# A change to a kernel

A Trainium2 kernel in raw Bass. Each change is traced through the code before it is run; then its result is given, and at the end why.

## The inputs

From the reference program:

~~~python
kernel_name = 'mk_xattn_ffn_d2_seqx_r8_79aa1a'
~~~

The reference program's inputs, by name, type and shape:

~~~text
x: float32 [32, 128, 128]
ctx_1024: float32 [32, 128, 128]
mask_Bx1xSxS2_ik0: int32 [32, 1, 128, 128]
L0_xattn_Wqkv: float32 [384, 128]
L0_xattn_Wout: float32 [128, 128]
L0_xattn_b_out: float32 [128]
L0_xattn_Wgate: float32 [128, 128]
L0_xattn_b_gate: float32 [128]
L0_xattn_gamma: float32 [128]
L0_xattn_beta: float32 [128]
L0_ffn_wqkv: float32 [2, 128, 1536]
L0_ffn_q_scale: float32 [2, 64]
L0_ffn_k_scale: float32 [2, 64]
L0_ffn_wo: float32 [2, 512, 128]
L0_ffn_ln_g: float32 [2, 128]
L0_ffn_ln_b: float32 [2, 128]
L0_ffn_w1: float32 [2, 128, 682]
L0_ffn_b1: float32 [2, 682]
L0_ffn_w2: float32 [2, 341, 128]
L0_ffn_b2: float32 [2, 128]
L1_xattn_Wq: float32 [128, 128]
L1_xattn_bq: float32 [128]
L1_xattn_Wk: float32 [128, 128]
L1_xattn_bk: float32 [128]
L1_xattn_Wv: float32 [128, 128]
L1_xattn_bv: float32 [128]
L1_xattn_Wo: float32 [128, 128]
L1_xattn_bo: float32 [128]
L1_ffn_gate_w: float32 [128, 8]
L1_ffn_gate_b: float32 [8]
L1_ffn_sw1: float32 [128, 128]
L1_ffn_sb1: float32 [128]
L1_ffn_sw2: float32 [128, 128]
L1_ffn_sb2: float32 [128]
L1_ffn_w1: float32 [8, 128, 128]
L1_ffn_b1: float32 [8, 128]
L1_ffn_w2: float32 [8, 128, 128]
L1_ffn_b2: float32 [8, 128]
~~~

## The kernel

This version passes the check below. Parts that the changes do not touch are left out, as marked.

~~~python
from contextlib import ExitStack
import concourse.bass as bass
import numpy as np
from concourse import mybir
F32 = mybir.dt.float32
BF16 = mybir.dt.bfloat16
I32 = mybir.dt.int32
U32 = mybir.dt.uint32
ALU = mybir.AluOpType
ACT = mybir.ActivationFunctionType
AX = mybir.AxisListType
P = 128
NSEQ = 32
PAIRS = NSEQ // 2
GROUP = 4
STEPS = NSEQ // GROUP // 2
NH, ND = 16, 8
WH, WD = 8, 64
SLOT = 64
LAYERS = 2
HID = 341
CHUNKS = [(0, 128), (128, 128), (256, HID - 256)]
EXPERTS = 8
EPS = 1e-5
MASKED = -1e9
CF = {}
# ... lines 27 to 31 left out
CF_COLS = _at
CB = {}
_at = 0
for _name, _n in (("ident", P), ("bias", 3 * P), ("band", P), ("band_t", P), ("pick_n", NH * P), ("pick_w", WH * P)):
    CB[_name] = slice(_at, _at + _n)
    _at += _n
CB_COLS = _at
def settle(eng, passed):
    eng.sem_inc(passed, 1)
class Chain:
    def __init__(self, eng, sem, step, per_step):
        self.eng, self.sem, self.base, self.per_step, self.n = eng, sem, step * per_step, per_step, 0
    def tag(self, ins):
        ins.then_inc(self.sem, 1)
        self.n += 1
    def wait(self):
        self.eng.wait_ge(self.sem, self.base + self.n)
    def end(self):
        assert self.n == self.per_step, (self.n, self.per_step)
def slot_head(slot):
    return 8 * (slot // 8) + 2 * (slot % 4) + slot % 8 // 4
def within(p, count):
    return not isinstance(p, int) or 0 <= p < count
def wait_of(eng, sem, p, per_step, k):
    if not isinstance(p, int) or p >= 0:
        eng.wait_ge(sem, p * per_step + k)
def run_steps(eng, step, count, ahead, behind):
    for it in range(-ahead, behind):
        step(it)
    with eng.Fori(behind, count - ahead) as it:
        step(it)
    for it in range(count - ahead, count + behind):
        step(it)
def narrow_stage(nc, g, first):
    tag = "n1_" if first else "n2_"
    with ExitStack() as ctx:
        def sb(name, shape, dt):
            return ctx.enter_context(nc.sbuf_tensor(tag + name, shape, dt))
        def ps(name, shape, dt):
            return ctx.enter_context(nc.psum_tensor(tag + name, shape, dt))
        used = []
        def sem(name):
            used.append(nc.alloc_semaphore(tag + name))
            return used[-1]
# ... lines 76 to 78 left out
        bias3 = cb[:, CB["bias"]].rearrange("p (t k) -> p t k", t=3)
        pick = cb[0:2 * NH, CB["pick_n"]].rearrange("p (h k) -> p h k", h=NH)
        w = g["w_n1"] if first else g["w_n2"]
        wqkv, wout = w[:, 0:3 * P], w[:, 3 * P:4 * P]
        NORMS = 2 if first else 1
# ... lines 84 to 93 left out
        rest2 = [sb(f"rest2{u}", [P, 2 * P], F32) for u in range(2)]
        stack = [sb(f"stack{u}", [P, 2, NH, SLOT], BF16) for u in range(2)]
        qT = [sb(f"qT{u}", [P, NH // 2, P], BF16) for u in range(2)]
        kT = [sb(f"kT{u}", [P, NH // 2, P], BF16) for u in range(2)]
        v_next = [sb(f"v_next{u}", [P, P], F32) for u in range(2)]
        vaug = [sb(f"vaug{u}", [P, NH, 32], F32) for u in range(2)]
        negmax = [sb(f"negmax{u}", [P, NH], F32) for u in range(2)]
        negrest = [sb(f"negrest{u}", [P, NH], F32) for u in range(2)]
        shift = [sb(f"shift{u}", [P, 2, NH], BF16) for u in range(2)]
        shiftT = [sb(f"shiftT{u}", [2 * NH, P], BF16) for u in range(2)]
        prob = [sb(f"prob{u}", [P, NH, P], F32) for u in range(2)]
        oT = [sb(f"oT{u}", [P, 4, P], F32) for u in range(2)]
        rsum = [sb(f"rsum{u}", [P, NH], F32) for u in range(2)]
        att = [sb(f"att{u}", [P, P], F32) for u in range(2)]
        attT = [sb(f"attT{u}", [P, P], F32) for u in range(2)]
# ... lines 109 to 115 left out
        z_rstd = sb("z_rstd", [P, 2], F32)
        front = [ps(f"front{u}", [P, 512], F32) for u in range(2)]
        tile = [ps(f"tile{u}", [P, 1024], F32) for u in range(2)]
        obank = [ps(f"obank{u}", [P, 512], F32) for u in range(2)]
        stats_ready, rstd_ready = sem("stats_ready"), sem("rstd_ready")
        z_ready, ctx_ready = sem("z_ready"), sem("ctx_ready")
        zT_ready, xT_ready, qkv_ready, v_ready = sem("zT_ready"), sem("xT_ready"), sem("qkv_ready"), sem("v_ready")
        rot_ready, split_ready, vaug_ready = sem("rot_ready"), sem("split_ready"), sem("vaug_ready")
        stackT_ready, qT_ready, kT_ready = sem("stackT_ready"), sem("qT_ready"), sem("kT_ready")
        scores_ready, max_done = sem("scores_ready"), sem("max_done")
        shift_ready, shiftT_psum, shiftT_ready = sem("shift_ready"), sem("shiftT_psum"), sem("shiftT_ready")
        shifted_ready, exp_done, pv_ready = sem("shifted_ready"), sem("exp_done"), sem("pv_ready")
        oT_ready, o_ready, att_ready = sem("oT_ready"), sem("o_ready"), sem("att_ready")
# ... lines 129 to 135 left out
        def heads(ap, n=4):
            return ap.unsqueeze(1).broadcast_to([P, n, P])
# ... lines 138 to 141 left out
        def _(dve):
# ... lines 143 to 185 left out
            def normed(p):
                dve.wait_ge(rstd_ready, p * NORMS + NORMS)
                wait_of(dve, zT_ready, p - 1, 2, 2)
                source = xn_all if first else x_all
                for u in range(2):
                    dve.tensor_scalar(z_in[u][:, 0, :], source[:, 2 * p + u, :], mv[:, u, 0, 0:1],
                                      rstd[:, 2 * u:2 * u + 1], ALU.subtract, ALU.mult).then_inc(z_ready, 1)
            def rotate(p):
                ch = Chain(dve, dve_rot, p, 4 if first else 2)
                if first and isinstance(p, int) and p == 0:
                    dve.wait_ge(g["tables_loaded"], g["tables_count"])
                for u in range(2):
                    dve.wait_ge(v_ready, p * 2 + u + 1)
                    wait_of(dve, split_ready, p - 1, 2, u + 1)
                    qk = front[u][:, 0:2 * P]
                    if first:
                        ch.tag(dve.tensor_tensor(rot[u][:, :], qk, cf[:, CF["rope_c"]], ALU.mult))
                        ch.tag(dve.tensor_tensor(
                            rot_b[u][:, :].rearrange("p (h t r) -> p h t r", t=2, r=4),
                            qk.rearrange("p (h t r) -> p h t r", t=2, r=4)[:, :, ::-1, :],
                            cf[:, CF["rope_s"]].rearrange("p (h t r) -> p h t r", t=2, r=4), ALU.mult))
                        ch.wait()
                        dve.tensor_tensor(rot[u][:, :], rot[u][:, :], rot_b[u][:, :],
                                          ALU.add).then_inc(rot_ready, 1)
                    else:
                        ch.tag(dve.tensor_tensor(rot[u][:, :], qk, g["row_n2"][:, 0:2 * P], ALU.add))
                        ch.wait()
                        dve.tensor_scalar(rot[u][:, 0:P], rot[u][:, 0:P], g["q_scale"][:, 2 * p + u, :], None,
                                          ALU.mult).then_inc(rot_ready, 1)
                ch.end()
            def row_max(p, c, u):
                dve.wait_ge(scores_ready, p * 4 + 2 * c + u + 1)
                dve.tensor_reduce(negmax[u][:, 8 * c:8 * c + 8], tile[u][:, :].rearrange("p (h k) -> p h k", h=8),
                                  AX.X, ALU.max, negate=True).then_inc(max_done, 1)
            def shifts(p):
                ch = Chain(dve, dve_shift, p, 4)
                dve.wait_ge(max_done, p * 4 + 4)
                for u in range(2):
                    ch.tag(dve.tensor_copy(shift[u][:, 0, :], negmax[u][:, :]))
                ch.wait()
                for u in range(2):
                    ch.tag(dve.tensor_tensor(negrest[u][:, :], negmax[u][:, :], shift[u][:, 0, :], ALU.subtract))
                ch.wait()
                for u in range(2):
                    dve.tensor_copy(shift[u][:, 1, :], negrest[u][:, :]).then_inc(shift_ready, 1)
                for u in range(2):
                    dve.wait_ge(shiftT_psum, p * 2 + u + 1)
                    dve.tensor_copy(shiftT[u][:, :],
                                    tile[u][0:2 * NH, 0:64].bitcast(BF16)).then_inc(shiftT_ready, 1)
                ch.end()
            def divide(p, u, ch):
                dve.wait_ge(o_ready, p * 2 + u + 1)
                o = obank[u][:, :].rearrange("p (h r) -> p h r", r=32)
                ch.tag(dve.reciprocal(rsum[u][:, :], o[:, :, ND]))
                ch.wait()
                dve.tensor_tensor(att[u][:, :].rearrange("p (h r) -> p h r", r=ND), o[:, :, 0:ND],
                                  rsum[u][:, :].unsqueeze(2).broadcast_to([P, NH, ND]),
                                  ALU.mult).then_inc(att_ready, 1)
            def add_to_x(p, ch):
                for u in range(2):
                    xb = x_all[:, 2 * p + u, :]
                    if first:
                        xn = xn_all[:, 2 * p + u, :]
                        dve.wait_ge(gate_ready, p * 2 + u + 1)
                        ch.tag(dve.tensor_tensor(with_out[u][:, :], obank[u][:, 256:384], g["row_n1"][:, 0:P],
                                                 ALU.add))
                        ch.wait()
                        ch.tag(dve.tensor_tensor(mix[u][:, 0, :], with_out[u][:, :], xn, ALU.subtract))
                        ch.wait()
                        ch.tag(dve.scalar_tensor_tensor(out=mix[u][:, 1, :], in0=gate[u][:, :], scalar=1.0,
                                                        in1=mix[u][:, 0, :], op0=ALU.add, op1=ALU.mult))
                        ch.wait()
                        ch.tag(dve.scalar_tensor_tensor(out=mix[u][:, 2, :], in0=mix[u][:, 1, :], scalar=0.5,
                                                        in1=xn, op0=ALU.mult, op1=ALU.add))
                        ch.wait()
                        dve.tensor_tensor(xb, xb, mix[u][:, 2, :], ALU.add).then_inc(x_done, 1)
                    else:
                        dve.wait_ge(ao_ready, p * 2 + u + 1)
                        ch.tag(dve.tensor_tensor(mix[u][:, 0, :], obank[u][:, P:2 * P], g["row_n2"][:, 3 * P:4 * P],
                                                 ALU.add))
                        ch.wait()
                        dve.tensor_tensor(xb, xb, mix[u][:, 0, :], ALU.add).then_inc(x_done, 1)
            def z_norm_stats(p):
                ch = Chain(dve, dve_z, p, 1)
                dve.wait_ge(x_done, p * 2 + 2)
                settle(dve, g["passed"])
                for u in range(2):
                    last = dve.bn_stats(z_stats[:, u, :], x_all[:, 2 * p + u, :])
                ch.tag(last)
                ch.wait()
                settle(dve, g["passed"])
                for u in range(2):
# ... lines 278 to 280 left out
            def z_normed(p):
                dve.wait_ge(z_rstd_ready, p + 1)
                for u in range(2):
                    dve.tensor_scalar(z_all[:, 2 * p + u, :], x_all[:, 2 * p + u, :], z_mv[:, u, 0:1],
                                      z_rstd[:, u:u + 1], ALU.subtract, ALU.mult)
            def step(it):
# ... lines 287 to 290 left out
                if within(attend, PAIRS):
                    for u in range(2):
                        dve.wait_ge(stackT_ready, attend * 2 + u + 1)
                        dve.tensor_copy(qT[u][:, :, :].rearrange("p h q -> p (h q)"),
                                        tile[u][:, 0:512].bitcast(BF16)).then_inc(qT_ready, 1)
                if within(after, PAIRS):
                    ch_out = Chain(dve, dve_out, after, 10 if first else 4)
# ... lines 298 to 321 left out
        def _(pool):
# ... lines 323 to 335 left out
            def cast(out, src):
                return pool.tensor_scalar(out, src, 1.0, 0.0, ALU.mult, ALU.add)
            def inverse_deviation(p, n, ch):
                pool.wait_ge(stats_ready, p * NORMS + n + 1)
                settle(pool, g["passed"])
                of = slice(0, 2 if first else 1)
                ch.tag(pool.tensor_scalar(pairs(var_eps)[:, :, of], mv[:, :, of, 1], EPS, 1.0, ALU.add, ALU.mult))
                ch.wait()
                pool.tensor_tensor(pairs(rstd)[:, :, of], pairs(var_eps)[:, :, of], pairs(minus_half)[:, :, of],
                                   ALU.pow).then_inc(rstd_ready, 1)
            def split(p, u, ch):
# ... lines 347 to 349 left out
                def slots(which, a, b, step=1):
                    v = stack[u][:, which, :, 0:6 * ND].rearrange("p h (s r) -> p h s r", r=ND)
                    return v[:, :, a:b:step, :]
                def part(buf, which, n):
                    v = buf[u][:, which * P:(which + 1) * P].rearrange("p (h r) -> p h r", r=ND)
                    return v.unsqueeze(2).broadcast_to([P, NH, n, ND])
                both = lambda s: stack[u][:, :, :, s * ND:(s + 1) * ND]
                whole = lambda buf: buf[u][:, :].rearrange("p (a h r) -> p a h r", a=2, r=ND)
# ... lines 358 to 372 left out
            def z_inverse_deviation(p):
                ch = Chain(pool, pool_z, p, 1)
                pool.wait_ge(z_stats_ready, p + 1)
                settle(pool, g["passed"])
                ch.tag(pool.tensor_scalar(z_var_eps[:, :], z_mv[:, :, 1], EPS, 1.0, ALU.add, ALU.mult))
                ch.wait()
                pool.tensor_tensor(z_rstd[:, :], z_var_eps[:, :], minus_half[:, 0:2], ALU.pow).then_inc(
                    z_rstd_ready, 1)
                ch.end()
            def step(it):
                norm, project = it + 2, it + 1
                if within(it, PAIRS):
                    for u in range(2):
                        pool.wait_ge(v_ready, it * 2 + u + 1)
                        wait_of(pool, pv_ready, it - 1, 2, u + 1)
                        settle(pool, g["passed"])
# ... lines 389 to 411 left out
        def _(act):
            if first:
                act.wait_ge(g["tables_loaded"], g["tables_count"])
            def step(it):
                norm, project, after = it + 2, it + 1, it - 1
                if within(it, PAIRS):
                    for u in range(2):
                        act.wait_ge(stackT_ready, it * 2 + u + 1)
                        act.activation(kT[u][:, :, :].rearrange("p h k -> p (h k)"),
                                       tile[u][:, 512:1024].bitcast(BF16), ACT.Copy).then_inc(kT_ready, 1)
                if within(project, PAIRS):
                    for u in range(2):
                        act.wait_ge(zT_ready, project * 2 + u + 1)
                        zT = front[u][:, 0:2 * P]
                        out = xT[u][:, :, :].rearrange("p s t -> p (s t)")
                        if first:
# ... lines 428 to 431 left out
                    for u in range(2):
                        act.wait_ge(qkv_ready, project * 2 + u + 1)
                        wait_of(act, vaug_ready, project - 1, 2, u + 1)
                        act.activation(v_next[u][:, :], front[u][:, 2 * P:3 * P], ACT.Copy).then_inc(v_ready, 1)
                if within(norm, PAIRS) and not first:
                    wait_of(act, zT_ready, norm - 1, 2, 2)
# ... lines 438 to 452 left out
                if within(it, PAIRS):
                    for c in range(2):
                        for u in range(2):
                            act.wait_ge(shifted_ready, it * 4 + 2 * c + u + 1)
                            act.activation(prob[u][:, 8 * c:8 * c + 8, :].rearrange("p h q -> p (h q)"),
                                           tile[u][:, :], ACT.Exp).then_inc(exp_done, 1)
                    for u in range(2):
                        act.wait_ge(pv_ready, it * 2 + u + 1)
# ... lines 461 to 464 left out
        def _(pe):
            if first:
                pe.wait_ge(g["tables_loaded"], g["tables_count"])
                pe.wait_ge(g["set_up"], 3)
            def stack_pair(u, h):
                rows = slice(SLOT * (h % 2), SLOT * (h % 2) + SLOT)
                return qT[u][rows, h // 2, :], kT[u][rows, h // 2, :]
            def transpose_stack(p, u):
                pe.wait_ge(split_ready, p * 2 + u + 1)
                wait_of(pe, exp_done, p - 1, 4, 2 + u + 1)
                for which in range(2):
                    into = tile[u][:, 512 * which:512 * which + 512].bitcast(BF16)
                    for pair in range(NH // 2):
                        last = pe.transpose(into[:, pair * P:(pair + 1) * P],
                                            stack[u][:, which, 2 * pair:2 * pair + 2, :]
                                            .rearrange("p h s -> p (h s)"), identb)
                last.then_inc(stackT_ready, 1)
            def transpose_inputs(p, u):
                pe.wait_ge(z_ready, p * 2 + u + 1)
                pe.wait_ge(ctx_ready, p * 2 + u + 1)
                wait_of(pe, rot_ready, p - 1, 2, u + 1)
                pe.transpose(front[u][:, 0:P], z_in[u][:, 0, :], ident)
                pe.transpose(front[u][:, P:2 * P], z_in[u][:, 1, :], ident).then_inc(zT_ready, 1)
            def project_inputs(p, u):
                pe.wait_ge(xT_ready, p * 2 + u + 1)
                for which, at in ((0, 0), (1, P), (1, 2 * P)):
                    last = pe.matmul(front[u][:, at:at + P], xT[u][:, which, :], wqkv[:, at:at + P], start=True,
                                     stop=True)
                last.then_inc(qkv_ready, 1)
            def scores(p, u, c):
                if c == 0:
                    pe.wait_ge(qT_ready, p * 2 + u + 1)
                    pe.wait_ge(kT_ready, p * 2 + u + 1)
                else:
                    pe.wait_ge(max_done, p * 4 + u + 1)
                for half in range(2):
                    if not first:
                        pe.matmul(tile[u][:, 512 * half:512 * half + 512], identb,
                                  heads(g["neg_mask"][:, 2 * p + u, :]), start=True, stop=False,
                                  skip_group_check=True)
                for j in range(8):
                    slot = 4 * (j % 2) + j // 2
                    q, k = stack_pair(u, slot_head(8 * c + slot))
                    last = pe.matmul(tile[u][:, P * slot:P * (slot + 1)], q, k, start=first, stop=True,
                                     skip_group_check=True)
                last.then_inc(scores_ready, 1)
            def shifted_scores(p, u, c):
                if c == 0:
                    pe.wait_ge(shiftT_ready, p * 2 + u + 1)
                else:
                    pe.wait_ge(exp_done, p * 4 + u + 1)
                for half in range(2):
                    bank = tile[u][:, 512 * half:512 * half + 512]
                    if first:
                        for t in range(3):
                            pe.matmul(bank, identb, heads(bias3[:, t, :]), start=(t == 0), stop=False,
                                      skip_group_check=True)
                    else:
                        pe.matmul(bank, identb, heads(g["neg_maskT"][:, 2 * p + u, :]), start=True, stop=False,
                                  skip_group_check=True)
                for j in range(8):
                    slot = 4 * (j % 2) + j // 2
                    q, k = stack_pair(u, slot_head(8 * c + slot))
                    pe.matmul(tile[u][:, P * slot:P * (slot + 1)], k, q, start=False, stop=False,
                              skip_group_check=True)
                for slot in range(8):
                    last = pe.matmul(tile[u][:, P * slot:P * (slot + 1)], pick[:, 8 * c + slot, :],
                                     shiftT[u][:, :], start=False, stop=True, skip_group_check=True)
                last.then_inc(shifted_ready, 1)
            def values(p, u, c):
                if c == 0:
                    pe.wait_ge(vaug_ready, p * 2 + u + 1)
                    wait_of(pe, x_done, p - 1, 2, u + 1)
                else:
                    pe.wait_ge(exp_done, p * 4 + 2 + u + 1)
                for h in range(8 * c, 8 * c + 8):
                    row = 32 * (h % 4)
                    slot = 8 * c + 4 * (h % 2) + h % 8 // 2
                    last = pe.matmul(obank[u][row:row + 32, P * (h // 4):P * (h // 4) + P], vaug[u][:, h, :],
                                     prob[u][:, slot, :], start=True, stop=True)
                return last
            def turn_back(p, u):
                pe.wait_ge(oT_ready, p * 2 + u + 1)
                for n in range(4):
                    last = pe.transpose(obank[u][:, n * P:(n + 1) * P], oT[u][:, n, :], ident)
                last.then_inc(o_ready, 1)
            def transpose_attended(p, u):
                pe.wait_ge(att_ready, p * 2 + u + 1)
                pe.transpose(obank[u][:, 0:P], att[u][:, :], ident).then_inc(attT_psum, 1)
            def project_attended(p, u):
                pe.wait_ge(attT_ready, p * 2 + u + 1)
                if first:
                    pe.matmul(obank[u][:, 2 * P:3 * P], attT[u][:, :], wout, start=True, stop=True)
                    pe.matmul(obank[u][:, P:2 * P], wout, attT[u][:, :], start=True,
                              stop=True).then_inc(ao_ready, 1)
                else:
                    pe.matmul(obank[u][:, P:2 * P], attT[u][:, :], wout, start=True,
                              stop=True).then_inc(ao_ready, 1)
            def project_gate(p, u):
                pe.wait_ge(aoT_ready, p * 2 + u + 1)
                pe.matmul(obank[u][:, 384:512], g["ones_row"][0:1, :], g["row_n1"][0:1, P:2 * P], start=True,
                          stop=False)
                pe.matmul(obank[u][:, 384:512], aoT[u][:, :], w[:, 4 * P:5 * P], start=False,
                          stop=True).then_inc(gate_psum, 1)
            def step(it):
                project, after = it + 1, it - 1
                is_now, is_next, is_last = within(it, PAIRS), within(project, PAIRS), within(after, PAIRS)
                if is_now:
                    for u in range(2):
                        transpose_stack(it, u)
                if is_next:
                    for u in range(2):
                        transpose_inputs(project, u)
                for u in range(2):
                    if is_last:
                        turn_back(after, u)
                    if is_now:
                        scores(it, u, 0)
                if is_now:
                    scores(it, 0, 1)
                if is_next:
                    project_inputs(project, 0)
                    if first:
                        project_inputs(project, 1)
                if is_now:
                    scores(it, 1, 1)
                if is_last:
                    for u in range(2):
                        transpose_attended(after, u)
                if is_next and not first:
                    project_inputs(project, 1)
                if is_last:
                    for u in range(2):
                        project_attended(after, u)
                if is_last and first:
                    for u in range(2):
                        project_gate(after, u)
                if is_now:
                    for u in range(2):
                        pe.wait_ge(shift_ready, it * 2 + u + 1)
                        pe.transpose(tile[u][0:2 * NH, 0:64].bitcast(BF16),
                                     shift[u][:, :, :].rearrange("p t h -> p (t h)"), identb).then_inc(shiftT_psum, 1)
                    for u in range(2):
                        shifted_scores(it, u, 0)
                    for u in range(2):
                        shifted_scores(it, u, 1)
                        values(it, u, 0)
                    for u in range(2):
                        values(it, u, 1).then_inc(pv_ready, 1)
            run_steps(pe, step, PAIRS, 2, 1)
    nc.clear_and_free_semaphores(used)
    nc.all_engine_barrier()
def mask_stage(nc, g):
    N = 2 * GROUP
    with ExitStack() as ctx:
        row_max = ctx.enter_context(nc.sbuf_tensor("mk_row_max", [P, NSEQ], F32))
        mask = ctx.enter_context(nc.sbuf_tensor("mk_mask", [P, NSEQ, P], I32))
        turned = [ctx.enter_context(nc.psum_tensor(f"mk_turned{k}", [P, 512], F32)) for k in range(NSEQ // N)]
        mask_loaded = [ctx.enter_context(nc.semaphore(f"mk_mask_loaded{k}")) for k in range(NSEQ // N)]
        neg_mask_ready = ctx.enter_context(nc.semaphore("mk_neg_mask_ready"))
        row_max_ready = ctx.enter_context(nc.semaphore("mk_row_max_ready"))
        turned_ready = ctx.enter_context(nc.semaphore("mk_turned_ready"))
        block = ctx.enter_context(nc.Block())
        parts = [slice(N * k, N * (k + 1)) for k in range(NSEQ // N)]
        @block.sync
        def _(sp):
            for k, seqs in enumerate(parts):
                sp.dma_start(mask[:, seqs, :], g["d_mask"][seqs, 0, :, :].rearrange("b q k -> q b k")
                             ).then_inc(mask_loaded[k], 16)
        @block.vector
        def _(dve):
            for k, seqs in enumerate(parts):
                dve.wait_ge(mask_loaded[k], 16)
                dve.tensor_scalar(g["neg_mask"][:, seqs, :], mask[:, seqs, :], 0.0, MASKED, ALU.is_equal,
                                  ALU.mult).then_inc(neg_mask_ready, 1)
            for k, seqs in enumerate(parts):
                dve.wait_ge(neg_mask_ready, k + 1)
                dve.tensor_reduce(row_max[:, seqs], g["neg_mask"][:, seqs, :], AX.X, ALU.max).then_inc(
                    row_max_ready, 1)
            dve.wait_ge(row_max_ready, NSEQ // N)
            dve.tensor_scalar(g["q_scale"][:, :, 0], row_max[:, :], 0.0, float(ND) ** -0.5, ALU.is_equal, ALU.mult)
        @block.tensor
        def _(pe):
            for k, seqs in enumerate(parts):
                pe.wait_ge(neg_mask_ready, k + 1)
                for n in range(N):
                    last = pe.transpose(turned[k][:, :].bitcast(BF16)[:, n * P:(n + 1) * P],
                                        g["neg_mask"][:, N * k + n, :], g["cb"][:, CB["ident"]])
                last.then_inc(turned_ready, 1)
        @block.scalar
        def _(act):
            for k, seqs in enumerate(parts):
                act.wait_ge(turned_ready, k + 1)
                act.activation(g["neg_maskT"][:, seqs, :].rearrange("p n q -> p (n q)"),
                               turned[k][:, :].bitcast(BF16), ACT.Copy)
WIDE_SEMS = ["wqkv_loaded", "wo_loaded", "gain_loaded", "tables_ready", "dve_rot", "pool_norm", "zc_ready",
             "raw_ready", "square_ready", "norm2_ready", "half_turn_ready", "inv_norm_ready", "rot_ready",
             "scores_ready", "max_ready", "exp_done", "inv_sum_ready", "prob_ready", "probT_psum", "first_probT_ready",
             "second_probT_ready",
             "pv_ready", "out_ready", "z_done", "edge_ready", "zT_ready", "hT_ready", "qk_ready", "v_psum", "v_ready", "v_taken",
             "qkT_psum", "qkT_ready", "attT_ready"]
def load_wide_weights(sp, g, s, one):
    sp.dma_start(g["wqkv"][:, :], g["d_wqkv"][one, :, :].rearrange("a p n -> p (a n)")).then_inc(s["wqkv_loaded"], 16)
    sp.dma_start(g["wo"][:, :, :], g["d_wo"][one, :, :].rearrange("a (c p) n -> p (a c) n", p=P)).then_inc(
        s["wo_loaded"], 16)
    for k, name in enumerate(("d_qs", "d_ks")):
        sp.dma_start(g["qk_gain"][:, k, :], g[name][one, :].broadcast_to([P, WD])).then_inc(s["gain_loaded"], 16)
def wide_stage(nc, g, layer, s, glu):
    with ExitStack() as ctx:
        def sb(name, shape, dt):
            return ctx.enter_context(nc.sbuf_tensor("w_" + name, shape, dt))
        def ps(name, shape, dt):
            return ctx.enter_context(nc.psum_tensor("w_" + name, shape, dt))
# ... lines 678 to 680 left out
        IN = WH * WD
# ... lines 682 to 703 left out
        v_bank = ps("v_bank", [P, IN], F32)
        tile = [ps(f"tile{u}", [P, 1024], F32) for u in range(2)]
        obank = ps("obank", [P, 512], F32)
        block = ctx.enter_context(nc.Block())
        n0 = layer * PAIRS
        def wait(eng, name, p, per_step, k):
            if not isinstance(p, int) or p >= 0:
                eng.wait_ge(s[name], (n0 + p) * per_step + k)
        @block.sync
        def _(sp):
            load_glu_weights(sp, g, glu, bass.ds(layer, 1))
            for k in range(3):
                wait(sp, "z_done", PAIRS // 4 * (k + 1) - 1, 2, 2)
                load_before(sp, g, k, glu["before_rest" if k else "before_first"])
        @block.vector
        def _(dve):
# ... lines 720 to 730 left out
            def norms_and_cosines(p, u, ch):
                wait(dve, "raw_ready", p, 2, u + 1)
                wait(dve, "qkT_psum", p - 1, 2, u + 1)
                for a in range(2):
                    by_head = lambda buf: buf[u][:, a * IN:(a + 1) * IN].rearrange("p (h r) -> p h r", h=WH)
                    last = dve.tensor_tensor(by_head(rot), by_head(raw),
                                             rot_c[:, a, :].unsqueeze(1).broadcast_to([P, WH, WD]), ALU.mult)
                ch.tag(last)
            def squared_norms(p, u):
                wait(dve, "square_ready", p, 2, u + 1)
                dve.tensor_reduce(norm2[u][:, :], square[u][:, :].rearrange("p (h r) -> p h r", r=WD), AX.X,
                                  ALU.add).then_inc(s["norm2_ready"], 1)
            def add_sines(p, u, ch):
                wait(dve, "half_turn_ready", p, 2, u + 1)
                ch.wait()
                ch.tag(dve.tensor_tensor(rot[u][:, :], rot[u][:, :], half_turn[u][:, :], ALU.add))
            def normalise(p, u, ch):
                ch.wait()
                wait(dve, "inv_norm_ready", p, 2, u + 1)
                by_head = rot[u][:, :].rearrange("p (h r) -> p h r", r=WD)
                dve.tensor_tensor(by_head, by_head, inv_norm[u][:, :].unsqueeze(2).broadcast_to([P, 2 * WH, WD]),
                                  ALU.mult).then_inc(s["rot_ready"], 1)
            def row_max(p, u):
                wait(dve, "scores_ready", p, 2, u + 1)
                dve.tensor_reduce(negmax[u][:, :], tile[u][:, :].rearrange("p (h k) -> p h k", h=WH), AX.X,
                                  ALU.max, negate=True).then_inc(s["max_ready"], 1)
            def divide(p, u):
                for half in range(2):
                    slots = slice(4 * half, 4 * half + 4)
                    wait(dve, "exp_done", p, 4, 2 * u + half + 1)
                    dve.reciprocal(inv_sum[u][:, slots], row_sum[u][:, slots]).then_inc(s["inv_sum_ready"], 1)
                    wait(dve, "inv_sum_ready", p, 4, 2 * u + half + 1)
                    dve.tensor_tensor(prob[u][:, slots, :], prob[u][:, slots, :],
                                      inv_sum[u][:, slots].unsqueeze(2).broadcast_to([P, 4, P]),
                                      ALU.mult).then_inc(s["prob_ready"], 1)
            def take_first_probT(p):
                wait(dve, "probT_psum", p, 2, 1)
                dve.tensor_copy(probT[0][:, :, :].rearrange("p h q -> p (h q)"), tile[0][:, :]).then_inc(
                    s["first_probT_ready"], 1)
            def add_to_z(p, u):
                wait(dve, "out_ready", p, 2, u + 1)
                zb = z_all[:, 2 * p + u, :]
                dve.tensor_tensor(zb, zb, obank[:, 0:P], ALU.add).then_inc(s["z_done"], 1)
# ... lines 774 to 805 left out
        def _(pool):
            pool.wait_ge(s["tables_ready"], layer + 1)
            settle(pool, g["passed"])
            def half_turns(p, u):
                wait(pool, "raw_ready", p, 2, u + 1)
                for a in range(2):
                    for t in range(2):
                        half = lambda buf, t: buf[u][:, a * IN:(a + 1) * IN].rearrange(
                            "p (h t r) -> p h t r", h=WH, t=2)[:, :, t, :]
                        table = rot_s[:, a, t * WD // 2:(t + 1) * WD // 2].unsqueeze(1).broadcast_to(
                            [P, WH, WD // 2])
                        last = pool.tensor_tensor(half(half_turn, t), half(raw, 1 - t), table, ALU.mult)
                last.then_inc(s["half_turn_ready"], 1)
            def take_values(p, u):
                wait(pool, "v_ready", p, 2, u + 1)
                wait(pool, "pv_ready", p - 1, 2, u + 1)
                settle(pool, g["passed"])
                pool.tensor_scalar(value[u][:, :, :].rearrange("p h r -> p (h r)"), v_next[u][:, :], 1.0, 0.0,
                                   ALU.mult, ALU.add).then_inc(s["v_taken"], 1)
            def inverse_norms(p, u, ch):
                wait(pool, "norm2_ready", p, 2, u + 1)
                settle(pool, g["passed"])
                ch.tag(pool.tensor_scalar(clipped[u][:, :], norm2[u][:, :], 1e-24, 1.0, ALU.max, ALU.mult))
                ch.wait()
                pool.tensor_tensor(inv_norm[u][:, :], clipped[u][:, :], g["minus_half"][:, 0:2 * WH],
                                   ALU.pow).then_inc(s["inv_norm_ready"], 1)
# ... lines 832 to 851 left out
        def _(act):
            act.wait_ge(s["edge_ready"], 2 * layer + 2)
            settle(act, g["passed"])
            def copy_z(p, u):
                act.activation(zc[u][:, :], z_all[:, 2 * p + u, :], ACT.Copy).then_inc(s["zc_ready"], 1)
            def shift_tokens(p, u):
                wait(act, "zT_ready", p, 1, 1)
                at = P * u
                act.activation(hT[u][0:WD, :], v_bank[0:WD, at:at + P], ACT.Copy)
                act.activation(hT[u][WD:P, 1:P], v_bank[WD:P, at:at + P - 1], ACT.Copy).then_inc(s["hT_ready"], 1)
            def take_qk(p, u):
                wait(act, "qk_ready", p, 2, u + 1)
                wait(act, "rot_ready", p - 1, 2, u + 1)
                act.activation(raw[u][:, :], qk_bank[:, :], ACT.Copy).then_inc(s["raw_ready"], 1)
                act.activation(square[u][:, :], qk_bank[:, :], ACT.Square).then_inc(s["square_ready"], 1)
            def take_v(p, u):
                wait(act, "v_psum", p, 2, u + 1)
                wait(act, "v_taken", p - 1, 2, u + 1)
                act.activation(v_next[u][:, :], v_bank[:, :], ACT.Copy).then_inc(s["v_ready"], 1)
            def take_qkT(p, u):
                wait(act, "qkT_psum", p, 2, u + 1)
                act.activation(qkT[u][:, :, :].rearrange("p h k -> p (h k)"), tile[u][:, :],
                               ACT.Copy).then_inc(s["qkT_ready"], 1)
            def exponentials(p, u, half):
                wait(act, "max_ready", p, 2, u + 1)
                for slot in range(4 * half, 4 * half + 4):
                    last = act.activation(prob[u][:, slot, :], tile[u][:, slot * P:(slot + 1) * P], ACT.Exp,
                                          bias=negmax[u][:, slot:slot + 1], accum_out=row_sum[u][:, slot:slot + 1])
                last.then_inc(s["exp_done"], 1)
            def take_second_probT(p):
                wait(act, "probT_psum", p, 2, 2)
                act.activation(probT[1][:, :, :].rearrange("p h q -> p (h q)"), tile[1][:, :], ACT.Copy).then_inc(
                    s["second_probT_ready"], 1)
            def take_attT(p, u):
                wait(act, "pv_ready", p, 2, u + 1)
                act.activation(attT[u][:, :, :].rearrange("p c q -> p (c q)"), obank[:, :],
                               ACT.Copy).then_inc(s["attT_ready"], 1)
# ... lines 889 to 924 left out
        def _(pe):
# ... lines 926 to 928 left out
            def transpose_z(p):
                wait(pe, "v_ready", p - 1, 2, 2)
                for u in range(2):
                    wait(pe, "zc_ready", p, 2, u + 1)
                    last = pe.transpose(v_bank[:, u * P:(u + 1) * P], zc[u][:, :], ident)
                last.then_inc(s["zT_ready"], 1)
            def project_qkv(p, u):
# ... lines 936 to 938 left out
                else:
                    wait(pe, "square_ready", p, 2, 1)
                    wait(pe, "v_ready", p, 2, 1)
                for half in range(2):
                    last = pe.matmul(qk_bank[:, 512 * half:512 * half + 512], hT[u][:, :],
# ... lines 944 to 947 left out
            def transpose_qk(p, u):
                wait(pe, "rot_ready", p, 2, u + 1)
                wait(pe, ("first_probT_ready", "second_probT_ready")[u], p - 1, 1, 1)
                for j in range(WH):
                    last = pe.transpose(tile[u][:, j * P:(j + 1) * P], rot[u][:, j * P:(j + 1) * P], ident)
                last.then_inc(s["qkT_psum"], 1)
            def scores(p, u):
                wait(pe, "qkT_ready", p, 2, u + 1)
                for half in range(2):
                    bank = tile[u][:, 512 * half:512 * half + 512]
                    pe.matmul(bank, identb, band.unsqueeze(1).broadcast_to([P, 4, P]), start=True, stop=False,
                              skip_group_check=True)
                for j in range(8):
                    slot = 4 * (j % 2) + j // 2
                    h = slot_head(slot)
                    rows = slice(WD * (h % 2), WD * (h % 2) + WD)
                    last = pe.matmul(tile[u][:, P * slot:P * (slot + 1)], qkT[u][rows, h // 2, :],
                                     qkT[u][rows, WH // 2 + h // 2, :], start=False, stop=True,
                                     skip_group_check=True)
                last.then_inc(s["scores_ready"], 1)
            def transpose_prob(p, u):
                for slot in range(WH):
                    if slot % 4 == 0:
                        wait(pe, "prob_ready", p, 4, 2 * u + slot // 4 + 1)
                    last = pe.transpose(tile[u][:, slot * P:(slot + 1) * P], prob[u][:, slot, :], ident)
                last.then_inc(s["probT_psum"], 1)
            def times_values(p, u):
                wait(pe, ("first_probT_ready", "second_probT_ready")[u], p, 1, 1)
                wait(pe, "v_taken", p, 2, u + 1)
                if u == 0:
                    wait(pe, "z_done", p - 1, 2, 2)
                else:
                    wait(pe, "z_done", p, 2, 1)
                for h in range(WH):
                    row, at = WD * (h % 2), P * (h // 2)
                    last = pe.matmul(obank[row:row + WD, at:at + P], value[u][:, h, :],
                                     probT[u][:, 4 * (h % 2) + h // 2, :], start=True, stop=True)
                last.then_inc(s["pv_ready"], 1)
            def project_attended(p, u):
                wait(pe, "attT_ready", p, 2, u + 1)
                for c in range(4):
                    last = pe.matmul(obank[:, 0:P], attT[u][:, c, :], wo[:, c, :], start=(c == 0), stop=(c == 3))
                last.then_inc(s["out_ready"], 1)
# ... lines 991 to 1020 left out
GLU_SEMS = ["before_first", "before_rest", "w1_loaded", "w2_loaded", "b1_loaded", "ln_loaded",
# ... lines 1022 to 1036 left out
def load_before(sp, g, k, sem):
    seqs = slice(NSEQ // 4 * k, NSEQ // 4 * (k + 1))
    sp.dma_start(g["before"][1:P, seqs, :], g["z"][0:P - 1, seqs, WD:P]).then_inc(sem, 16)
def glu_stage(nc, g, layer, s, wide):
    with ExitStack() as ctx:
        def sb(name, shape, dt):
            return ctx.enter_context(nc.sbuf_tensor("m_" + name, shape, dt))
        def ps(name, shape, dt):
            return ctx.enter_context(nc.psum_tensor("m_" + name, shape, dt))
        z_all, cf = g["z"], g["cf"]
        ident = cf[:, CF["ident"]]
        N = GROUP * P
        LAST = CHUNKS[2][1]
        w1, w2, b1, ln, before = g["glu_w1"], g["glu_w2"], g["glu_b1"], g["glu_ln"], g["before"]
# ... lines 1051 to 1064 left out
        def wait(eng, name, p, per_step, k):
            if not isinstance(p, int) or p >= 0:
                eng.wait_ge(s[name], (n0 + p) * per_step + k)
        def chunk_before(eng, name, p, i):
            if not isinstance(p, int) or p > 0 or i >= 2:
                eng.wait_ge(s[name], (n0 + p) * 6 + i - 1)
        @block.sync
        def _(sp):
            load_before(sp, g, 3, s["before_rest"])
            load_wide_weights(sp, g, wide, slice(LAYERS - 1, LAYERS))
# ... lines 1075 to 1092 left out
            def normed(p, u):
                wait(dve, "rstd_ready", p, 2, u + 1)
                wait(dve, "turn_ready", p - 1, 2, u + 1)
                for j in range(GROUP):
                    b = 2 * GROUP * p + (GROUP * u + j)
                    dve.tensor_scalar(hn[u][:, j, 0:WD], z_all[:, b, 0:WD], mv[u][:, j, 0:1], rstd[u][:, j:j + 1],
                                      ALU.subtract, ALU.mult)
                    last = dve.tensor_scalar(hn[u][:, j, WD:P], before[:, b, :], mv[u][:, j, 0:1],
                                             rstd[u][:, j:j + 1], ALU.subtract, ALU.mult)
                last.then_inc(s["hn_ready"], 1)
            def take_hT(p, u):
                if isinstance(p, int) and p == 0 and u == 0:
                    dve.wait_ge(s["ln_loaded"], 32 * layer + 32)
                wait(dve, "turn_ready", p, 2, u + 1)
                wait(dve, "lin_ready", p - 1, 6, 3 * u + 3)
                dve.tensor_scalar(hT[u][:, :], turn[u][:, :], ln[:, 0:1], ln[:, 1:2], ALU.mult,
                                  ALU.add).then_inc(s["hT_ready"], 1)
            def gate_chunk(p, i):
                u, c, rows = i // 3, i % 3, CHUNKS[i % 3][1]
                if isinstance(p, int) and p == 0 and i == 0:
                    dve.wait_ge(s["b1_loaded"], 96 * layer + 96)
                    dve.wait_ge(s["one_row"], 2 * layer + 2)
                wait(dve, "lin_ready", p, 6, i + 1)
                wait(dve, "gel_ready", p, 6, i + 1)
                wait(dve, "y_ready", p - 1, 2, u + 1)
                dve.scalar_tensor_tensor(out=gated[u][c][0:rows, :], in0=lin[i % 2][0:rows, :],
                                         scalar=b1[0:rows, 0, c:c + 1], in1=gel[i % 2][0:rows, :],
                                         op0=ALU.add, op1=ALU.mult).then_inc(s["gated_ready"], 1)
            def add_to_z(p, u):
                wait(dve, "y_ready", p, 2, u + 1)
                zs = z_all[:, bass.ds(2 * GROUP * p + GROUP * u, GROUP), :]
                dve.tensor_tensor(zs, zs, y[u][:, :, :], ALU.add).then_inc(s["z_done"], 1)
# ... lines 1125 to 1175 left out
            def step(it):
                for i in range(6):
                    c, rows = i % 3, CHUNKS[i % 3][1]
                    wait(act, "gate_ready", it, 6, i + 1)
                    chunk_before(act, "gated_ready", it, i)
                    act.activation(gel[i % 2][0:rows, :], gate[i % 2][0:rows, :], ACT.Gelu,
                                   bias=b1[0:rows, 1, c:c + 1]).then_inc(s["gel_ready"], 1)
# ... lines 1183 to 1187 left out
            def turn_tile(p, u):
                wait(pe, "hn_ready", p, 2, u + 1)
                wait(pe, "hT_ready", p - 1, 2, u + 1)
                for j in range(GROUP):
                    last = pe.transpose(turn[u][:, j * P:(j + 1) * P], hn[u][:, j, :], ident)
                last.then_inc(s["turn_ready"], 1)
            def project_chunk(p, i):
                u, c, (at, rows) = i // 3, i % 3, CHUNKS[i % 3]
                if isinstance(p, int) and p == 0 and i == 0:
                    pe.wait_ge(s["w1_loaded"], 16 * layer + 16)
                wait(pe, "hT_ready", p, 2, u + 1)
                chunk_before(pe, "gel_ready", p, i)
                pe.matmul(gate[i % 2][0:rows, :], w1[:, HID + at:HID + at + rows], hT[u][:, :], start=True,
                          stop=True).then_inc(s["gate_ready"], 1)
                chunk_before(pe, "gated_ready", p, i)
                pe.matmul(lin[i % 2][0:rows, :], w1[:, at:at + rows], hT[u][:, :], start=True,
                          stop=True).then_inc(s["lin_ready"], 1)
            def project_back(p, u):
                if isinstance(p, int) and p == 0 and u == 0:
                    pe.wait_ge(s["w2_loaded"], 64 * layer + 64)
                wait(pe, "gated_ready", p, 6, 3 * u + 3)
                wait(pe, "z_done", p - 1, 2, u + 1)
                for j in range(GROUP):
                    for c, (at, rows) in enumerate(CHUNKS):
                        rows = rows + 1 if c == 2 else rows
                        last = pe.matmul(y[u][:, j, :], gated[u][c][0:rows, j * P:(j + 1) * P], w2[0:rows, c, :],
                                         start=(c == 0), stop=(c == 2))
                last.then_inc(s["y_ready"], 1)
# ... lines 1216 to 1234 left out
def expert_stage(nc, g, out):
    with ExitStack() as ctx:
        def sb(name, shape, dt):
            return ctx.enter_context(nc.sbuf_tensor("x_" + name, shape, dt))
        def ps(name, shape, dt):
            return ctx.enter_context(nc.psum_tensor("x_" + name, shape, dt))
        def sem(name):
            return ctx.enter_context(nc.semaphore("x_" + name))
        x_all, z_all, cf = g["x"], g["z"], g["cf"]
        ident, iota = cf[:, CF["ident"]], cf[:, CF["iota"]]
        N = GROUP * P
        E, ALL = EXPERTS, EXPERTS + 1
        TILES = NSEQ // GROUP
        HALF = NSEQ // 2
        LAG = 2
# ... lines 1250 to 1341 left out
        def _(pool):
            pool.memset(weight[:, :, E:ALL], 1.0).then_inc(shared_one, 1)
        @block.sync
        def _(sp):
            with sp.Fori(0, TILES) as t:
                sp.wait_ge(y_used, t * ALL + ALL + 3)
                of = bass.ds(GROUP * t, GROUP)
                sp.dma_start(out[of, :, :].rearrange("b t d -> t b d"), x_all[:, of, :]).then_inc(stored, 16)
            sp.wait_ge(stored, 16 * TILES)
# ... lines 1351 to 1375 left out
            def route(i):
                half = i // (TILES // 2)
                pe.wait_ge(zT_ready, i + 1)
                for n in range(GROUP * i, GROUP * (i + 1)):
                    at = E * (n - HALF * half)
                    last = pe.matmul(y[half][:, at // P, at % P:at % P + E], zT_all[:, n, :], g["e_gate_w"][:, :],
                                     start=True, stop=True)
                if i % (TILES // 2) == TILES // 2 - 1:
                    last.then_inc(logits_ready, 1)
# ... lines 1385 to 1402 left out
            def hidden(t, e):
                pe.matmul(hid[e % 3][:, :], w1[:, e, :], zT_all[:, bass.ds(GROUP * t, GROUP), :], start=True,
                          stop=True).then_inc(hid_ready, 1)
            def project(t, e):
                pe.wait_ge(hg_ready, t * ALL + e + 1)
                pe.wait_ge(y_used, t * ALL + e + 1)
                if e == E:
                    pe.wait_ge(weightT_ready, t + 1)
                for j in range(GROUP):
                    if e == E:
                        pe.matmul(y[e % 3][:, j, :], weightT[:, j, :], b2[:, :], start=True, stop=False)
                    last = pe.matmul(y[e % 3][:, j, :], hg[e % 3][:, j * P:(j + 1) * P], w2[:, e, :],
                                     start=(e < E), stop=True)
                last.then_inc(y_ready, 1)
            def step(t):
                for e in range(ALL):
                    if within(t, TILES):
                        hidden(t, e)
                    if e >= LAG:
                        if within(t, TILES):
                            project(t, e - LAG)
                    elif within(t - 1, TILES):
                        project(t - 1, ALL + e - LAG)
            run_steps(pe, step, TILES, 0, 1)
def program(nc, d, out):
    with ExitStack() as ctx:
        def sb(name, shape, dt=F32):
            return ctx.enter_context(nc.sbuf_tensor(name, shape, dt))
        def sem(name):
            return ctx.enter_context(nc.semaphore(name))
# ... lines 1433 to 1480 left out
            def load_quarter(seqs, sem):
                for name, source in (("x", "x"), ("ctx", "ctx_1024")):
                    sp.dma_start(g[name][:, seqs, :], d[source][seqs, :, :].rearrange("b t d -> t b d")).then_inc(sem, 16)
# ... lines 1484 to 1500 left out
def constants():
# ... lines 1502 to 1510 left out
    c, s = np.tile(np.concatenate([c, c], 1), (1, NH)), np.tile(np.concatenate([-s, s], 1), (1, NH))
# ... lines 1512 to 1518 left out
    both = lambda a, b: np.concatenate([a, b], 1)
# ... lines 1520 to 1531 left out
    cb[:, CB["band_t"]] = band.T
    for name, heads in (("pick_n", NH), ("pick_w", WH)):
        pick = np.zeros((P, heads, P), f)
        for h in range(heads):
# ... lines 1536 to 1538 left out
def kernel(**inputs):
# ... lines 1540 to 1552 left out
    d = {name: nc.dram_tensor(f"in_{name}", a.shape, mybir.dt.from_np(a.dtype), kind="ExternalInput").ap()
         for name, a in arrays.items()}
    out = nc.dram_tensor("out", (NSEQ, P, P), F32, kind="ExternalOutput").ap()
# ... lines 1556 to 1559 left out
~~~

## The check

Each version is built for the chip and then run in the instruction-level simulator with its race detector on. The run must end, and the outputs must be finite and agree with the reference within bounds. A version can fail by a data race, a semaphore race, a deadlock, NaN or inf, wrong values, a read of memory that it has not written, or a refusal by the build. The simulator fills memory that was never written with NaN and refuses most reads of bytes that still belong to an earlier tile.

## Change 1, to the kernel above

~~~diff
--- before.py
+++ after.py
@@ -231,7 +231,7 @@
                 for u in range(2):
                     dve.wait_ge(shiftT_psum, p * 2 + u + 1)
                     dve.tensor_copy(shiftT[u][:, :],
-                                    tile[u][0:2 * NH, 0:64].bitcast(BF16)).then_inc(shiftT_ready, 1)
+                                    front[u][0:2 * NH, 384:448].bitcast(BF16)).then_inc(shiftT_ready, 1)
                 ch.end()
             def divide(p, u, ch):
                 dve.wait_ge(o_ready, p * 2 + u + 1)
@@ -508,9 +508,9 @@
                     last = pe.matmul(tile[u][:, P * slot:P * (slot + 1)], q, k, start=first, stop=True,
                                      skip_group_check=True)
                 last.then_inc(scores_ready, 1)
-            def shifted_scores(p, u, c):
+            def scores_and_bias(p, u, c):
                 if c == 0:
-                    pe.wait_ge(shiftT_ready, p * 2 + u + 1)
+                    pe.wait_ge(max_done, p * 4 + 2 + u + 1)
                 else:
                     pe.wait_ge(exp_done, p * 4 + u + 1)
                 for half in range(2):
@@ -527,6 +527,9 @@
                     q, k = stack_pair(u, slot_head(8 * c + slot))
                     pe.matmul(tile[u][:, P * slot:P * (slot + 1)], k, q, start=False, stop=False,
                               skip_group_check=True)
+            def less_maxima(p, u, c):
+                if c == 0:
+                    pe.wait_ge(shiftT_ready, p * 2 + u + 1)
                 for slot in range(8):
                     last = pe.matmul(tile[u][:, P * slot:P * (slot + 1)], pick[:, 8 * c + slot, :],
                                      shiftT[u][:, :], start=False, stop=True, skip_group_check=True)
@@ -601,13 +604,19 @@
                         project_gate(after, u)
                 if is_now:
                     for u in range(2):
+                        scores_and_bias(it, u, 0)
+                    for u in range(2):
+                        if is_next:
+                            pe.wait_ge(v_ready, project * 2 + u + 1)
+                        wait_of(pe, shiftT_ready, it - 1, 2, u + 1)
                         pe.wait_ge(shift_ready, it * 2 + u + 1)
-                        pe.transpose(tile[u][0:2 * NH, 0:64].bitcast(BF16),
+                        pe.transpose(front[u][0:2 * NH, 384:448].bitcast(BF16),
                                      shift[u][:, :, :].rearrange("p t h -> p (t h)"), identb).then_inc(shiftT_psum, 1)
                     for u in range(2):
-                        shifted_scores(it, u, 0)
-                    for u in range(2):
-                        shifted_scores(it, u, 1)
+                        less_maxima(it, u, 0)
+                    for u in range(2):
+                        scores_and_bias(it, u, 1)
+                        less_maxima(it, u, 1)
                         values(it, u, 0)
                     for u in range(2):
                         values(it, u, 1).then_inc(pv_ready, 1)
~~~

### Trace

1. The hunks, in order.
   - `shifts` (DVE): the source of the copy into `shiftT[u]` moves from `tile[u][0:32, 0:64]` to `front[u][0:32, 384:448]`, read as BF16.
   - `shifted_scores` becomes `scores_and_bias`; its c=0 wait changes from `shiftT_ready` to `max_done` at `p * 4 + 2 + u + 1`.
   - The `pick` matmuls become `less_maxima`, with the `shiftT_ready` wait for c=0 and the `shifted_ready` increment.
   - `step` (PE): `scores_and_bias(it, u, 0)` for both u; then per u, waits on `v_ready` (if is_next), `shiftT_ready` of it-1 and `shift_ready`, and the transpose into `front[u][0:32, 384:448]`; then `less_maxima` c=0 for both; then c=1 in both parts, and `values`.

2. Shapes and legality. `front[u]` is [128, 512] F32, one 2 KiB bank. Columns 384:448 as BF16 are 128 elements. `shift[u]` as [128, 32] transposes to [32, 128], and `shiftT[u]` is [32, 128]. The start byte is 1536, so every BF16 pair fills an aligned word. DVE may read PSUM in BF16. Does PE put anything else in these columns? The `front` writes are `[0:P]`, `[P:2 * P]` and `at:at + P` with at up to 256, ending at 384. The columns are free and no space is added.

3. May `scores_and_bias(p, u, 0)` overwrite `tile[u]` this early? `row_max` increments `max_done` in the order (c,u) = (0,0), (0,1), (1,0), (1,1), assuming the omitted DVE step keeps the order that its `scores_ready` counts use. For p=0, u=0 the wait is 3, which is the c=1 read of `tile[0]`; for u=1 it is 4, the c=1 read of `tile[1]`. At p=5 they are 23 and 24. The older readers, the qT and kT copies, were awaited by `scores` c=0. The DVE reader of shifts has left `tile`. Closed by `pe.wait_ge(max_done, p * 4 + 2 + u + 1)`.

4. Do the open sums in `tile[u]` survive until `less_maxima`? Each half-bank starts with an identity matmul, start=True over all 512 columns, setting every bit. QK adds with start=False. The intervening transpose would clear bits in its own bank, but that bank is now `front[u]`. So `pick` with start=False adds, as the Trainium skill's PSUM page says a matmul without first_mm does on set bits. Exp reads only after `shifted_ready`, which comes from the last `pick`. For c=1, `exp_done` at `p * 4 + u + 1` is the c=0 exp of that u, since ACT issues c outer and u inner. Closed.

5. Does the transpose damage `front[u]`? It clears the bank's bits, not its data. All `front` matmuls are start=True, stop=True, so nothing there accumulates later. The q, k values in 0:256 that `rotate` may still need are untouched, because 384:448 is disjoint. Already `project_inputs` issues three start=True matmuls in that bank, each clearing earlier bits while data stays.

6. Bank collision with ACT: the PSUM page forbids two engines on one bank and quadrant, even in different columns. ACT reads `front[u]` for xT and then v_next. At it=0 PE waits `v_ready` >= 2 + u + 1, which is the v_next copy of pair 1, after its xT copies. At it=15 there is no project; pair 15's v was awaited at it=14 (`v_ready` 31, 32). ACT reads this bank next only after `zT_ready` of pair it+2. Closed by `pe.wait_ge(v_ready, project * 2 + u + 1)`.

7. Bank collision with DVE: `rotate(project)` reads `front[u][:, 0:2 * P]` and starts after the same `v_ready`. Could it overlap the transpose? The DVE step order is left out, so both placements are tried.
   - Rotate before the shifts: in each u the reads of `front` are tagged and `ch.wait()` holds DVE until they finish. `shift_ready` is produced afterwards, and PE waits for it before the transpose.
   - Rotate after the shifts: `shifts` itself waits on `shiftT_psum` for u=0 and u=1, so both transposes are complete before DVE goes on.
   While DVE copies from `front[0]`, PE transposes into `front[1]`, another bank. Neither order overlaps.

8. The reader of the new columns: the next PE write to `front[u]` is `transpose_inputs(it+2, u)` in the next step. Is the DVE copy finished by then? `less_maxima(it, u, 0)` has `pe.wait_ge(shiftT_ready, p * 2 + u + 1)`, earlier on PE. At it=0 these are 1 and 2. The added wait on it-1 is redundant. ACT's later read follows that PE write.

9. Does the new `v_ready` wait close a cycle? It needs ACT's v_next(project), which needs `qkv_ready(project)` and `vaug_ready` of pair it. Both `project_inputs` calls are issued earlier in the same PE step, in either stage. `vaug_ready(it)` comes from Pool at the head of step(it), after `v_ready(it)` and `pv_ready(it-1)`, both from the preceding PE/ACT step. In ACT, v_next stands before Exp, so it does not depend on `shifted_ready`. DVE may wait in shifts for `shiftT_psum`, but no printed requirement of v_next needs a later DVE instruction: PE already passed `xT_ready`. At it=-1 there is no is_now; at it=15 no is_next. Pool's omitted lines lie inside this path, but step(it-1) delivered split(it), which PE used at the head of this step.

10. Remaining buffers. `shiftT[u]` is rewritten for p+1 only after `shiftT_psum` of p+1, whose transpose follows the c=1 `pick` of p on PE; the TensorE page says matmuls complete in program order. `shift[u]` is rewritten after `max_done` of p+1, which depends on later PE scores. `v_ready` rises only from ACT in order, `shiftT_ready` only from DVE, so no wait has alternative increments.

11. Values: the sum per bank is bias or mask, then QK, then the shifts, the same terms in the same order as before. `shiftT` comes from freshly written words, so no NaN fill is reached.

12. Weighing: no fault was found. The riskiest access is the transpose into the bank of `front[u]` that ACT and DVE share; the `v_ready` wait closes it for ACT, and `shift_ready` with the `shiftT_psum` wait for DVE. The remaining doubt is the omitted step order. The forecast is that the version passes.

Verdict before the run: it passes the check (chance of passing: 89 in 100).

### Result

The version passed the check.

## Why change 1 passed

A near version failed with a data race:

~~~text
PsumBankConflict: PSUM bank conflict (core 0): PE WRITE(n1_front0) and the earlier Activation READ(n1_front0) both use PSUM bank 0, partitions 0-31, and nothing orders them: the earlier instruction is Activation instruction #9 and engine PE is only synchronized with Activation instructions through #8.
Prior Instruction I-1077 : ACT Activation wait:S[n1_vaug_ready]>=1 out=[dt.float32@n1_v_next0_set:[[128, 128], [1, 128]]] in=[dt.float32@n1_front0_set+256:[[512, 128], [1, 128]], 0, 1, 0] func=ActivationFunctionType.Copy  update:S[n1_v_ready]++1
[cut]
~~~

From that version to this one:

~~~diff
--- before.py
+++ after.py
@@ -607,4 +607,6 @@
                         scores_and_bias(it, u, 0)
                     for u in range(2):
+                        if is_next:
+                            pe.wait_ge(v_ready, project * 2 + u + 1)
                         wait_of(pe, shiftT_ready, it - 1, 2, u + 1)
                         pe.wait_ge(shift_ready, it * 2 + u + 1)
~~~

The weak place is the new transpose into `front[u][0:2 * NH, 384:448]`. Its columns are free, since the printed `front` writes end at column 384, but the PSUM bank is shared with ACT's copy of `front[u][:, 2 * P:3 * P]` into `v_next`. The Trainium skill's PSUM page gives the rule: two engines must not use one bank and 32-partition quadrant at once, and disjoint columns do not help. The message applies the same rule.

In the passing version PE first executes `pe.wait_ge(v_ready, project * 2 + u + 1)`, and that copy is what increments `v_ready`. The near version differs only by lacking this guarded wait. Its message names ACT reading `n1_front0` at +256 into `n1_v_next0`, with `n1_vaug_ready` at 1: pair 1, u=0, so it=0. The PE write, on partitions 0-31, is likely the 32-row transpose; the message does not print that instruction. PE had waited `xT_ready` before projecting, but nothing tied it to the later v copy.

DVE is held off as well: `shift_ready` comes first, and `shifts` waits for `shiftT_psum` before going on. The sums in `tile[u]` stay open safely because the transpose clears bits in another bank. The simulator pass does not itself settle the chip; a chip run is not run.

The trace in hindsight. The forecast was right. Step 6 decided it: at it=0 the waits are 3 and 4, and at it=14 they are 31 and 32, each the v copy of the next pair; at it=15 no project remains. The near run confirms that this wait was needed.



Step 7 tried both DVE orders because the step is partly left out. The near message suggests that `rotate(project)` does not come before the shifts, as it would otherwise have ordered PE after the copy through `shift_ready`; that is likely, not printed. Steps 3 and 9 also leaned on left-out DVE and Pool lines. The pass settles the doubt about a deadlock and about `row_max` order as far as this run goes.

To carry over. When a PSUM scratch write moves to unused columns of another bank, list every other engine that reads or writes any column of that bank in the same quadrant, and find the wait that orders each such read or write with the new write.
